# A change to a kernel

A Trainium2 kernel in raw Bass. Each change is traced through the code before it is run; then its result is given, and at the end why.

## The inputs

From the reference program:

~~~python
kernel_name = 'mk_conv_preact_d4_conv_nchw16_r4_758e38'
~~~

The reference program's inputs, by name, type and shape:

~~~text
x: float32 [8, 16, 128, 128]
L0_conv_weights: float32 [16, 16, 3, 3]
L0_conv_biases: float32 [16]
L2_conv_weight: float32 [16, 16, 3, 3]
L3_conv_K: float32 [3, 3, 16, 16]
~~~

## The kernel

This version passes the check below. Parts that the changes do not touch are left out, as marked.

~~~python
import concourse.bass as bass
import numpy as np
from concourse import mybir
from contextlib import ExitStack
B, C, H, W = 8, 16, 128, 128
G = 8
GC = C // G
EPS = 1e-5
TAPS = 3
WIN = 8
OUT_ROWS = WIN - TAPS + 1
NBLK = -(-H // OUT_ROWS)
LAST_ROW = H + 1 - WIN
OP = OUT_ROWS * C
FULL = (NBLK - 1) * OUT_ROWS
SPLIT_G = [(0, 4), (4, 4), (8, 4), (12, 4), (16, 4), (20, 2)]
NG = len(SPLIT_G)
WN = TAPS * OP
NMAT = 4
ROUNDS = C // (2 * NMAT)
NCHK = C // NMAT
STEPS = 5
# ... lines 23 to 35 left out
    row, ch = q // C, q % C
# ... lines 37 to 61 left out
def at(per, b, n=0):
    return b * per + n
# ... lines 64 to 67 left out
def build(nc, x, w0, b0, w2, w3, consts, y, rows_dram):
    f32, f32r = mybir.dt.float32, mybir.dt.float32r
    ALU, ACT, AX = mybir.AluOpType, mybir.ActivationFunctionType, mybir.AxisListType
    ctx = ExitStack()
    with ctx:
        def sb(name, shape, dt=f32):
            return ctx.enter_context(nc.sbuf_tensor(name, shape, dt))
        def pb(name, shape):
            return ctx.enter_context(nc.psum_tensor(name, shape, f32))
        def sem(name):
            return ctx.enter_context(nc.semaphore(name))
# ... lines 79 to 87 left out
        ones_mean = sb("ones_mean", [128, 128])
        ones_var = sb("ones_var", [128, 128])
# ... lines 90 to 96 left out
        class Conv:
            def __init__(self, name, weights, d=None):
# ... lines 99 to 112 left out
                self.s_sum = sem(f"sum_{name}_ready")
# ... lines 114 to 121 left out
                self.s_chain = sem(f"chain_{name}")
        class Lodger:
            def __init__(self, name, own, host):
                self.name, self.base = name, own.base
                self.win, self.d, self.out, self.w, self.scaled = host.win, host.d, host.out, host.w, host.scaled
                self.col = sb(f"col_{name}", [128, 16])
                self.mv = sb(f"mv_{name}", [128, 2, 2])
                self.bn = sb(f"bn_{name}", [128, NBLK // 3 + 1, 6])
                self.s_stat, self.s_sum, self.s_ve, self.s_sd = own.s_stat, own.s_sum, own.s_ve, own.s_sd
                self.s_fix, self.s_w, self.s_dh, self.s_dl = own.s_fix, own.s_w, own.s_dh, own.s_dl
                self.s_acc, self.s_out, self.s_chain = own.s_acc, own.s_out, own.s_chain
        cA, cC = Conv("A", w0), Conv("C", w2)
        cD = Conv("D", w3, cA.d)
        cA1 = Lodger("A1", cA, cC)
        s_pad = sem("pad_C_ready")
        bias = sb("bias", [OP, 1])
# ... lines 138 to 149 stand in the diff
        top = sb("top", [2 * C, 1])
        diag = sb("diag", [2 * C, 2 * C])
        norms = sb("norms", [128, C])
        scl = sb("scl", [128, 4, C])
        conv_ps = [pb(f"conv_ps{i}", [128, 4, W]) for i in range(2)]
        R_ps = [pb(f"R_ps{s}", [128, NMAT, 128]) for s in range(2)]
        V_ps = [pb(f"V_ps{s}", [128, NMAT, 128]) for s in range(2)]
        win_ps = pb("win_ps", [128, 512])
        row_ps = pb("row_ps", [128, 512])
# ... lines 159 to 162 left out
        sB_bn, sB_sum, sB_ve, sB_sd = (sem(f"rows_B_{n}") for n in ("stat", "sum", "var", "sqrt"))
        sC_bn, sC_sum, sC_ve, sC_sd = (sem(f"rows_C_{n}") for n in ("stat", "sum", "var", "sqrt"))
        s_chainB = sem("chain_B")
# ... lines 166 to 169 left out
        s_V0 = sem("V0_ready")
        s_abs = sem("abs_sums_ready")
        s_nT = sem("norms_transposed")
        s_dg = sem("diag_ready")
        s_nB = sem("norms_spread")
        s_sc = sem("scales_ready")
        s_V0s = sem("V0_scaled")
# ... lines 177 to 184 stand in the diff
        s_x2 = sem("x2_ready")
        s_ycol = sem("y_column_ready")
        s_y = sem("y_stored")
        s_yrow = sem("y_last_row_stored")
# ... lines 189 to 199 left out
        n_xs = NCHK + 2
# ... lines 201 to 220 left out
        def rows_from_windows(eng, b, g, done=s_x1, first=0):
            if g == first:
                wait(eng, s_keep, at(1, b))
                wait(eng, s_U, at(NCHK, b - 1, 2))
# ... lines 225 to 227 left out
            for k in range(k0, k0 + kn):
# ... lines 229 to 231 left out
                else:
                    first_row = FULL - (LAST_ROW + 1)
                    eng.dma_start(x1[FULL:H, :, :], out[first_row * C:OP, k, :]).then_inc(s_x1, 16)
        def store_x2(sp, b, ch):
            if ch == 0:
                wait(sp, cC.s_win, at(16 * n_x2, b))
            sp.wait_ge(s_x2, at(NCHK, b, ch + 1))
            cs = slice(NMAT * ch, NMAT * (ch + 1))
            sp.dma_start(rows_dram[1:H + 1, cs, :], x2[:, cs, :]).then_inc(s_xs, 16)
        def store_x2_edges(sp, b):
            sp.wait_ge(s_x2, at(NCHK, b, NCHK))
            sp.dma_start(rows_dram[0:1, :, :], x2[H - 1:H, :, :]).then_inc(s_xs, 16)
            sp.dma_start(rows_dram[H + 1:H + 2, :, :], x2[0:1, :, :]).then_inc(s_xs, 16)
# ... lines 245 to 309 left out
        class Chain:
            def __init__(self, eng, s, per, b, done=0):
                self.eng, self.s, self.per, self.b, self.n = eng, s, per, b, done
            def __call__(self, ins):
                self.n += 1
                ins.then_inc(self.s, 1)
                self.eng.wait_ge(self.s, at(self.per, self.b, self.n))
# ... lines 317 to 319 left out
        NWIN_1, NWIN_2, NWIN_3 = 3, 8, 5
        NWIN = NWIN_1 + NWIN_2 + NWIN_3 + 2
        def is_tail(c, b):
            return c is cD and isinstance(b, int) and b == B - 1
        def shares(dve, link, c, b, main, last):
            rows, j = (OP, 2) if is_tail(c, b) else (128, 0)
            link(dve.tensor_tensor(col(c, PART, rows=rows), last, share[0:rows, j + 1:j + 2], ALU.mult))
            dve.scalar_tensor_tensor(col(c, SUM, rows=rows), main, share[0:rows, j:j + 1],
                                     col(c, PART, rows=rows), ALU.mult, ALU.add).then_inc(c.s_stat, 1)
        def win_stats_1(dve, c, b, *parts):
            n, last = (n_x3 if c is cD else n_x), NBLK // 3
            tail = is_tail(c, b)
            rows, src = (OP, cC.out) if tail else (128, c.win)
            for part in parts:
                turn = b if c is cD or (isinstance(b, int) and b == 0) else b - 1
                if c is cA1 and part < 2:
                    dve.wait_ge(*((s_xsp1, 16 * n_xs_sp), (s_xpool1, 16 * n))[part])
                elif c is cA and part == 0:
                    dve.wait_ge(s_xsp, at(16 * n_xs_sp, turn, 16 * n_xs_sp))
                elif not tail and c is not cA1 and part == (1 if c is cA else 0):
                    dve.wait_ge(c.s_win, at(16 * n, turn, 16 * n))
                for j in (range(3), range(3, 6), range(6, last))[part]:
                    if tail:
                        dve.wait_ge(cC.s_out, at(NG, b, (3 * j + 2) // SPLIT_G[0][1] + 1))
                    dve.bn_stats(c.bn[0:rows, j, :], src[:, 3 * j:3 * j + 3, :])
                if part == 2:
                    link = Chain(dve, c.s_chain, NWIN, b)
                    link(dve.bn_stats(c.bn[0:rows, last, :], src[:, NBLK - 1, :]))
                    dve.memset(col(c, SPARE), 0.0)
                    dve.bn_aggr(c.mv[0:rows, 0, :], c.bn[0:rows, 0:last, :])
                    link(dve.bn_aggr(c.mv[0:rows, 1, :], c.bn[0:rows, last, :]))
                    shares(dve, link, c, b, c.mv[0:rows, 0, 0:1], c.mv[0:rows, 1, 0:1])
                    assert link.n == NWIN_1
        def win_stats_2(dve, c, b):
            link = Chain(dve, c.s_chain, NWIN, b, NWIN_1)
            rows = OP if is_tail(c, b) else 128
            dve.wait_ge(c.s_sum, at(2, b, 1))
            link(dve.tensor_copy(col(c, MEAN), win_ps[:, 0:1]))
            dev2 = col(c, DEV, 2, rows=rows)
            link(dve.tensor_scalar(dev2, c.mv[0:rows, :, 0], col(c, MEAN, rows=rows), None, ALU.subtract))
            link(dve.tensor_tensor(dev2, dev2, dev2, ALU.mult))
            link(dve.tensor_tensor(dev2, dev2, c.mv[0:rows, :, 1], ALU.add))
            shares(dve, link, c, b, col(c, DEV, rows=rows), col(c, DEV + 1, rows=rows))
            link(dve.tensor_scalar(col(c, ADD, 2), edge_drop, col(c, MEAN), None, ALU.mult))
            link(dve.tensor_scalar(col(c, NEG), col(c, MEAN), -1.0, None, ALU.mult))
            if is_tail(c, b):
                dve.wait_ge(s_tail[0], 16 * n_tail[0])
            first = dve.tensor_scalar(c.win[:, 0, :], c.win[:, 0, :], edge_keep[:, 0:1], col(c, ADD),
                                      ALU.mult, ALU.add)
            if is_tail(c, b):
                first.then_inc(s_first, 1)
            if c is not cD:
                link(dve.tensor_tensor(col(c, OUTB, rows=OP), col(c, MEAN, rows=OP), bias[:, :], ALU.add))
            else:
                link(dve.tensor_copy(col(c, OUTB), col(c, MEAN)))
            if is_tail(c, b):
                dve.wait_ge(s_first, 1)
                dve.memset(col(c, SPARE), 0.0).then_inc(c.s_fix, 1)
            else:
                last_window(dve, c).then_inc(c.s_fix, 1)
            assert link.n == NWIN_1 + NWIN_2
# ... lines 381 to 390 stand in the diff
            conv_weights(dve, Chain(dve, c.s_chain, NWIN, b, NWIN - 2), c, b, col(c, INV))
        def conv_weights(dve, link, c, b, inv):
            if c is not cA1:
                wait(dve, c.s_acc, at(NG, b))
            if c is cC and isinstance(b, int) and b == 0:
                dve.wait_ge(cA.s_acc, 2 * NG)
            link(dve.scalar_tensor_tensor(c.scaled[:, :], c.base[:, :], inv, residual, ALU.mult, ALU.add))
            link(dve.tensor_copy(c.w[:, 0, :], c.scaled[:, :]))
            dve.tensor_tensor(c.w[:, 1, :], c.scaled[:, :], c.w[:, 0, :].bitcast(f32), ALU.subtract)\
                .then_inc(c.s_w, 1)
        def low_parts(dve, c, b, g):
            k0, kn = SPLIT_G[g]
            dve.wait_ge(c.s_dh, at(NG, b, g + 1))
            dve.scalar_tensor_tensor(c.d[:, 1, k0:k0 + kn, 1:W + 1], c.win[:, k0:k0 + kn, :], col(c, MEAN),
                                     c.d[:, 0, k0:k0 + kn, 1:W + 1].bitcast(f32),
                                     ALU.subtract, ALU.subtract).then_inc(c.s_dl, 1)
        def high_parts(act, c, b, g):
            k0, kn = SPLIT_G[g]
            if c is cD:
                if isinstance(b, int) and b + 2 >= B:
                    act.wait_ge(cA.s_acc, at(NG, B))
                else:
                    act.wait_ge(cA.s_acc, at(NG, b + 2, g + 1))
            if is_tail(c, b) and g == 2:
                act.wait_ge(s_tail[1], 16 * n_tail[1])
            if is_tail(c, b) and g == 4:
                act.wait_ge(s_tail[2], 16 * n_tail[2])
            if is_tail(c, b) and g == 5:
                act.wait_ge(s_last, 1)
            if g == 0:
                act.wait_ge(c.s_fix, at(1, b, 1))
                if c is not cA1:
                    wait(act, c.s_acc, at(NG, b))
                if c is cC and isinstance(b, int) and b == 0:
                    act.wait_ge(cA.s_acc, 2 * NG)
                if c is cA:
                    wait(act, cD.s_acc, at(NG, b - 2))
                if c is cC:
                    act.wait_ge(c.s_win, at(16 * n_x2, b, 16 * n_x2))
            act.activation(c.d[:, 0, k0:k0 + kn, 1:W + 1], c.win[:, k0:k0 + kn, :], ACT.Identity,
                           bias=col(c, NEG)).then_inc(c.s_dh, 1)
        def win_mean(pe, c, b):
            rows = OP if is_tail(c, b) else 128
            pe.wait_ge(c.s_stat, at(2, b, 1))
            pe.matmul(win_ps[:, 0:1], same_group[0:rows, :], col(c, SUM, rows=rows), start=True, stop=True)\
                .then_inc(c.s_sum, 1)
        def win_var(pe, c, b):
            rows = OP if is_tail(c, b) else 128
            pe.wait_ge(c.s_stat, at(2, b, 2))
            pe.matmul(win_ps[:, 1:2], same_group[0:rows, :], col(c, SUM, rows=rows), start=True, stop=True)\
# ... lines 441 to 456 stand in the diff
                                   mean.unsqueeze(2).broadcast_to([128, G, 2]), ALU.subtract))
            link(dve.scalar_tensor_tensor(sq, d, float(GC * W // 2), d, ALU.mult, ALU.mult))
# ... lines 459 to 478 stand in the diff
            if g == 0:
                pe.wait_ge(c.s_w, at(1, b, 1))
            pe.wait_ge(c.s_dl, at(NG, b, g + 1))
            if c is cC:
                pe.wait_ge(s_pad, at(NG, b, g + 1))
            if beside and g < 2:
                pe.wait_ge(s_V0, at(NCHK, b + 1, 2 + g + 1))
            elif g >= 2:
                pe.wait_ge(c.s_out, at(NG, b, g - 1))
            elif prev is not None:
                pe.wait_ge(prev[0].s_out, at(NG, prev[1], NG - 1 + g))
            n = 0
            for dx in range(TAPS):
                for wp, dp in ((0, 0), (0, 1), (1, 0)):
                    ins = pe.matmul(conv_ps[g % 2][0:OP, 0:kn, :], c.w[:, wp, dx * OP:(dx + 1) * OP],
                                    c.d[:, dp, k0:k0 + kn, dx:dx + W], start=n == 0, stop=n == 8)
                    n += 1
            ins.then_inc(c.s_acc, 1)
        def conv_out(act, c, b, g):
            k0, kn = SPLIT_G[g]
            act.wait_ge(c.s_acc, at(NG, b, g + 1))
            if g == 0:
# ... lines 501 to 509 left out
                if c is cD:
                    wait(act, s_y, at(16 * n_y, b))
            wn = W - 1 if c is cD else W
            act.activation(c.out[:, k0:k0 + kn, 0:wn], conv_ps[g % 2][0:OP, 0:kn, 0:wn], ACT.Identity,
                           bias=col(c, OUTB, rows=OP)).then_inc(c.s_out, 1)
        def copy_column(pool, out, in_):
# ... lines 516 to 519 left out
            else:
                ones = ones.unsqueeze(2)
            return pool.tensor_tensor(out, in_, ones, ALU.mult)
        def y_column(pool, i):
# ... lines 524 to 537 stand in the diff
            if prev and nxt2:
                for g in SP_X:
                    load_x(sp, i + 2, g)
            store_x2(sp, i, 0)
# ... lines 542 to 549 left out
            for g in range(NG):
                load_x2(sp, i, g)
            if prev:
                store_y(sp, i - 1)
# ... lines 554 to 560 stand in the diff
            ins.then_inc(s_Gr, 1)
        def pe_norms(pe, b, prev, nxt):
            wait(pe, s_x2, at(NCHK, b))
            for ch in range(NCHK):
                if ch == NCHK - 1:
                    pe_gram(pe, b, 0)
                pe.wait_ge(s_DN, at(NCHK, b, ch + 1))
# ... lines 568 to 572 left out
                for m in range(NMAT):
                    ins = pe.transpose(T_ps[ch][:, m, :], DN[:, NMAT * ch + m, :], ident)
                ins.then_inc(s_T, 1)
            pe_gram(pe, b, 1)
            for g in range(NG):
                if nxt and prev and g == 1:
                    win_mean(pe, cA, b + 1)
                if prev:
                    conv_group(pe, cC, b - 1, g, None, True)
                if g == 2:
                    pe.wait_ge(s_abs, at(1, b, 1))
                    pe.transpose(row_ps[0:2 * C, 128:256], sums[:, :, :].rearrange("p a c -> p (a c)"), ident)\
                        .then_inc(s_nT, 1)
                if g == 3:
# ... lines 587 to 620 stand in the diff
                if prev and nxt and g == 2:
# ... lines 622 to 642 stand in the diff
            i = B - 1
            for g in range(NG):
                conv_group(pe, cC, i, g, (cD, i - 1))
            win_mean(pe, cD, i)
            win_var(pe, cD, i)
# ... lines 648 to 652 left out
        def act_norms(act, b, prev, nxt):
            for ch in range(NCHK):
                act.wait_ge(s_T, at(NCHK, b, ch + 1))
                act.activation(V[ch][:, :, :], T_ps[ch][:, :, :], ACT.Copy).then_inc(s_V0, 1)
            for g in range(NG):
                if prev and g < 2:
                    high_parts(act, cC, b - 1, 2 + 2 * g)
                    high_parts(act, cC, b - 1, 3 + 2 * g)
                if prev:
# ... lines 662 to 672 stand in the diff
            wait(act, s_xs, at(16 * n_xs, b))
            c1 = NMAT * NCHK // 2
# ... lines 675 to 709 stand in the diff
            high_parts(act, cC, i, 0)
            high_parts(act, cC, i, 1)
        def act_end(act):
            i = B - 1
            for g in range(2, NG):
                high_parts(act, cC, i, g)
            for g in range(NG):
                conv_out(act, cC, i, g)
            win_sqrt(act, cD, i)
            for g in range(NG):
                high_parts(act, cD, i, g)
# ... lines 721 to 727 stand in the diff
            for ch in range(NCHK):
                dve.wait_ge(s_DN, at(NCHK, b, ch + 1))
                dve.tensor_reduce(sums[:, 0, NMAT * ch:NMAT * (ch + 1)], DN[:, NMAT * ch:NMAT * (ch + 1), :],
                                  AX.X, ALU.add, apply_absolute_value=True)
            if prev:
                low_parts(dve, cC, b - 1, 2)
                low_parts(dve, cC, b - 1, 3)
            for ch in range(NCHK):
                dve.wait_ge(s_V0, at(NCHK, b, ch + 1))
                ins = dve.tensor_reduce(sums[:, 1, NMAT * ch:NMAT * (ch + 1)], V[ch][:, :, :],
                                        AX.X, ALU.add, apply_absolute_value=True)
            ins.then_inc(s_abs, 1)
            if prev:
                low_parts(dve, cC, b - 1, 4)
                low_parts(dve, cC, b - 1, 5)
            dve.wait_ge(s_nT, at(1, b, 1))
            link(dve.tensor_reduce(top[:, :], row_ps[0:2 * C, 128:256], AX.X, ALU.max))
            dve.tensor_scalar(diag[:, :], ident[0:2 * C, 0:2 * C], top[:, :], None, ALU.mult)\
                .then_inc(s_dg, 1)
            if nxt and prev:
# ... lines 748 to 788 stand in the diff
                                  U[ch][:, :, :], ALU.add).then_inc(s_x2, 1)
        def dve_rows_C_mean(dve, link, b):
            row_stats_2(dve, link, sC_bn, sC_sum, tC, b)
            link(dve.tensor_tensor(pick[:, 0, :], tC[:, 0, :], onehot, ALU.mult))
            link(dve.tensor_reduce(col(cC, MEAN), pick[:, 0, :], AX.X, ALU.add))
            dve.tensor_scalar(col(cC, NEG), col(cC, MEAN), -1.0, None, ALU.mult).then_inc(cC.s_fix, 1)
            link(dve.tensor_copy(col(cC, OUTB), col(cC, MEAN)))
        def dve_rows_C_weights(dve, link, b):
            row_stats_4(dve, link, sC_sd, tC, b)
            link(dve.tensor_tensor(pick[:, 1, :], tC[:, 1, :], onehot, ALU.mult))
            link(dve.tensor_reduce(col(cC, INV), pick[:, 1, :], AX.X, ALU.add))
            conv_weights(dve, link, cC, b, col(cC, INV))
            assert link.n == perRC, link.n
        def dve_rows_B_end(dve, link, b):
            row_stats_4(dve, link, sB_sd, tB, b)
            link(dve.tensor_tensor(tB[:, 4, :], tB[:, 2, :], tB[:, 1, :], ALU.mult))
            assert link.n == NROW_B, link.n
        def stationary(dve, c, dy):
# ... lines 807 to 809 left out
            dve.tensor_tensor(
                tmp if dy else base,
                c.compact[:, dy, :, :].unsqueeze(2).broadcast_to([128, TAPS, OUT_ROWS, C]),
                tap_mask[:, dy, :].unsqueeze(1).unsqueeze(3).broadcast_to([128, TAPS, OUT_ROWS, C]),
                ALU.mult).then_inc(s_toep, 1)
            dve.wait_ge(s_toep, n)
            if dy:
                dve.tensor_tensor(base, base, tmp, ALU.add).then_inc(s_toep, 1)
                dve.wait_ge(s_toep, n + 1)
# ... lines 819 to 840 stand in the diff
            dve_R0(dve, i, 3)
            if prev and nxt:
                win_stats_2(dve, cD, i - 1)
            if nxt2:
                win_stats_1(dve, cA, i + 2, 0)
            if prev and nxt:
                win_stats_3(dve, cD, i - 1)
# ... lines 848 to 898 stand in the diff
            if nxt:
                dve_rows_B_end(dve, link_B, i + 1)
            dve_rows_C_weights(dve, link, i)
            low_parts(dve, cC, i, 0)
            low_parts(dve, cC, i, 1)
        def dve_end(dve):
            for g in range(2, NG):
                low_parts(dve, cC, B - 1, g)
            win_stats_1(dve, cD, B - 1, 0, 1, 2)
            win_stats_2(dve, cD, B - 1)
            win_stats_3(dve, cD, B - 1)
            win_weights(dve, cD, B - 1)
            for g in range(NG):
# ... lines 912 to 916 left out
                low_parts(dve, cD, B - 1, g)
        def pool_DN(pool, b):
            pool.wait_ge(sB_bn, at(2, b, 2))
            wait(pool, s_Gr, at(NCHK, b))
            for ch in range(NCHK):
                gs = slice(ch * NMAT // GC, (ch + 1) * NMAT // GC)
                pool.tensor_tensor(
                    DN[:, NMAT * ch:NMAT * (ch + 1), :].rearrange("p (g a) w -> p g (a w)", a=GC),
                    x1[:, NMAT * ch:NMAT * (ch + 1), :].rearrange("p (g a) w -> p g (a w)", a=GC),
                    tB[:, 0, gs].unsqueeze(2).broadcast_to([128, NMAT // GC, GC * W]),
                    ALU.subtract).then_inc(s_DN, 1)
        def pool_pads(pool, b, *groups):
            for g in groups:
                k0, kn = SPLIT_G[g]
                pool.wait_ge(cC.s_dl, at(NG, b, g + 1))
                d = cC.d[:, :, k0:k0 + kn, :]
# ... lines 933 to 944 stand in the diff
            for ch in range(NCHK):
                pool.wait_ge(s_sc, at(1, i, 1))
# ... lines 947 to 964 stand in the diff
        def cycles(eng, cycle):
            cycle(eng, 0, False, True, True)
            cycle(eng, 1, True, True, True)
# ... lines 968 to 971 left out
        def load_taps(sp, c):
            sp.dma_start(c.compact[:, :, :, :].rearrange("p y x c -> p (y x c)"),
                         bass.AP(tensor=c.weights.tensor, offset=c.weights.offset,
                                 ap=[[0, WIN], [TAPS * TAPS * C, C], [1, TAPS * TAPS * C]]))\
                .then_inc(s_wld if c is cA else s_wrest, 16)
# ... lines 977 to 999 left out
        def _(pool):
# ... lines 1001 to 1003 left out
            pool.memset(ones_mean[:, :], 1.0 / (GC * W)).then_inc(s_init, 1)
            pool.memset(ones_var[:, :], 1.0 / (GC * H * W)).then_inc(s_init, 1)
# ... lines 1006 to 1116 left out
~~~

## The check

Each version is built for the chip and then run in the instruction-level simulator with its race detector on. The run must end, and the outputs must be finite and agree with the reference within bounds. A version can fail by a data race, a semaphore race, a deadlock, NaN or inf, wrong values, a read of memory that it has not written, or a refusal by the build. The simulator fills memory that was never written with NaN and refuses most reads of bytes that still belong to an earlier tile.

## Change 1, to the kernel above

~~~diff
--- before.py
+++ after.py
@@ -138,12 +138,13 @@
         x1 = sb("x1", [H, C, W])
         x2 = sb("x2", [H, C, W])
         DN = sb("DN", [H, C, W])
-        st = sb("st", [128, G, 6])
-        dev = sb("dev", [128, 2, G * 2])
+        stB, stC = sb("stB", [128, G, 6]), sb("stC", [128, G, 6])
+        devB, devC = sb("devB", [128, 2, G * 2]), sb("devC", [128, 2, G * 2])
         tB = sb("tB", [128, 6, G])
         tC = sb("tC", [128, 6, G])
         pick = sb("pick", [128, 2, G])
-        R = [[sb(f"R{s}{j}", [128, NMAT, 128]) for j in range(2)] for s in range(2)]
+        E, X, XX, S, T0 = ([sb(f"{n}{s}", [128, NMAT, 128]) for s in range(2)]
+                           for n in ("E", "X", "XX", "S", "T"))
         V = [sb(f"V{ch}", [128, NMAT, 128]) for ch in range(NCHK)]
         U = [sb(f"U{ch}", [128, NMAT, 128]) for ch in range(NCHK)]
         sums = sb("sums", [128, 2, C])
@@ -177,8 +178,14 @@
         s_R0 = sem("R0_ready")
         s_Rp = sem("R_product")
         s_Vp = sem("V_product")
-        s_R = sem("R_ready")
+        s_R = sem("powers_copied")
+        s_TW = sem("T_copied")
         s_V = sem("V_ready")
+        s_pair = sem("x_plus_xx_ready")
+        s_S = sem("S_ready")
+        s_Y = sem("Y_ready")
+        s_W = sem("W_ready")
+        s_UT = sem("T_added")
         s_U = sem("U_ready")
         s_keep = sem("x1_kept")
         s_xs = sem("x2_stored")
@@ -381,10 +388,13 @@
         def last_window(dve, c):
             return dve.tensor_scalar(c.win[:, NBLK - 1, :], c.win[:, NBLK - 1, :], edge_keep[:, 1:2],
                                      col(c, ADD + 1), ALU.mult, ALU.add)
-        def win_stats_3(dve, c, b):
-            link = Chain(dve, c.s_chain, NWIN, b, NWIN_1 + NWIN_2)
+        def win_ve(dve, c, b):
             dve.wait_ge(c.s_sum, at(2, b, 2))
             dve.tensor_scalar(col(c, VE), win_ps[:, 1:2], EPS, None, ALU.add).then_inc(c.s_ve, 1)
+        def win_stats_3(dve, c, b, ve=True):
+            link = Chain(dve, c.s_chain, NWIN, b, NWIN_1 + NWIN_2)
+            if ve:
+                win_ve(dve, c, b)
             dve.wait_ge(c.s_sd, at(1, b, 1))
             newton(dve, link, col(c, INV), col(c, VE), col(c, SD), col(c, T1), col(c, T2))
         def win_weights(dve, c, b):
@@ -441,16 +451,18 @@
                 .then_inc(c.s_sum, 1)
         NROW = 4 + 5
         def row_stats_1(dve, rows, s_bn, half):
+            st = stB if s_bn is sB_bn else stC
             for g in range(half * G // 2, (half + 1) * G // 2):
                 ins = dve.bn_stats(st[:, g, :], rows[:, GC * g:GC * (g + 1), :])
             if half == 1:
                 ins.then_inc(s_bn, 1)
         def row_stats_2(dve, link, s_bn, s_sum, t, b):
+            st, dev, ps = row_tiles(s_bn)
             mean = t[:, 0, :]
             halves = st[:, :, :].rearrange("p g (a t) -> p (g a) t", t=3)
             dve.wait_ge(s_bn, at(2, b, 1))
             dve.wait_ge(s_sum, at(2, b, 1))
-            link(dve.tensor_reduce(mean, row_ps[:, 0:2 * G].rearrange("p (g a) -> p g a", a=2), AX.X, ALU.add))
+            link(dve.tensor_reduce(mean, ps[:, 0:2 * G].rearrange("p (g a) -> p g a", a=2), AX.X, ALU.add))
             d, sq = dev[:, 0, :], dev[:, 1, :]
             link(dve.tensor_tensor(d.rearrange("p (g a) -> p g a", a=2),
                                    halves[:, :, 1].rearrange("p (g a) -> p g a", a=2),
@@ -459,20 +471,25 @@
             dve.tensor_tensor(sq, sq, halves[:, :, 2], ALU.add).then_inc(s_bn, 1)
         def row_stats_3(dve, link, s_sum, s_ve, t, b):
             dve.wait_ge(s_sum, at(2, b, 2))
-            link(dve.tensor_reduce(t[:, 4, :], row_ps[:, 2 * G:4 * G].rearrange("p (g a) -> p g a", a=2),
+            ps = row_ps if s_sum is sB_sum else win_ps[:, 128:256]
+            link(dve.tensor_reduce(t[:, 4, :], ps[:, 2 * G:4 * G].rearrange("p (g a) -> p g a", a=2),
                                    AX.X, ALU.add))
             dve.tensor_scalar(t[:, 2, :], t[:, 4, :], EPS, None, ALU.add).then_inc(s_ve, 1)
         def row_stats_4(dve, link, s_sd, t, b):
             dve.wait_ge(s_sd, at(1, b, 1))
             newton(dve, link, t[:, 1, :], t[:, 2, :], t[:, 3, :], t[:, 4, :], t[:, 5, :])
+        def row_tiles(s_bn):
+            return (stB, devB, row_ps) if s_bn is sB_bn else (stC, devC, win_ps[:, 128:256])
         def row_mean(pe, s_bn, s_sum, b):
+            st, dev, ps = row_tiles(s_bn)
             pe.wait_ge(s_bn, at(2, b, 1))
-            pe.matmul(row_ps[:, 0:2 * G], ones_mean[:, :],
+            pe.matmul(ps[:, 0:2 * G], ones_mean[:, :],
                       st[:, :, :].rearrange("p g (a t) -> p (g a) t", t=3)[:, :, 1],
                       start=True, stop=True).then_inc(s_sum, 1)
         def row_var(pe, s_bn, s_sum, b):
+            st, dev, ps = row_tiles(s_bn)
             pe.wait_ge(s_bn, at(2, b, 2))
-            pe.matmul(row_ps[:, 2 * G:4 * G], ones_var[:, :], dev[:, 1, :], start=True, stop=True)\
+            pe.matmul(ps[:, 2 * G:4 * G], ones_var[:, :], dev[:, 1, :], start=True, stop=True)\
                 .then_inc(s_sum, 1)
         def conv_group(pe, c, b, g, prev, beside=False):
             k0, kn = SPLIT_G[g]
@@ -524,14 +541,13 @@
             pool.wait_ge(cC.s_out, at(NG, i, NG))
             wait(pool, s_y, at(16 * n_y, i))
             copy_column(pool, cD.out[:, :, W - 1:W], cC.out[:, :, W - 1:W]).then_inc(s_ycol, 1)
-        per_R = NCHK * (STEPS - 1)
-        per_V = NCHK * (STEPS - 1)
-        per_Vp = NCHK * STEPS
+        per_P = 4 * NCHK
         T_ps = [V_ps[0], V_ps[1], conv_ps[0], conv_ps[1]]
-        def n_R(r, k, s):
-            return 2 * (STEPS - 1) * r + 2 * k + s + 1
-        def n_Vp(r, k, s):
-            return 2 * STEPS * r + 2 * k + s + 1
+        P_X, P_XX, P_UU, P_P = 0, 1, 2, 3
+        V_V, V_U, V_T, V_Z = 0, 1, 2, 3
+        C_X, C_XX, C_U, C_UU = 0, 1, 2, 3
+        def nth(r, k, s):
+            return 8 * r + 2 * k + s + 1
         def sp_cycle(sp, i, prev, nxt, nxt2):
             if prev:
                 windows_from_windows(sp, i - 1)
@@ -554,7 +570,7 @@
         def pe_gram(pe, b, ch):
             s = ch % 2
             if ch >= 2:
-                pe.wait_ge(s_R, at(per_R, b, n_R(0, STEPS - 2, s)))
+                pe.wait_ge(s_W, at(NCHK, b, s + 1))
             for m in range(NMAT):
                 ins = pe.matmul(R_ps[s][:, m, :], DN[:, NMAT * ch + m, :], DN[:, NMAT * ch + m, :],
                                 start=True, stop=True)
@@ -587,34 +603,65 @@
                     pe.wait_ge(s_dg, at(1, b, 1))
                     pe.matmul(row_ps[:, 256:256 + 2 * C], ones_all[0:2 * C, :], diag[:, :],
                               start=True, stop=True).then_inc(s_nB, 1)
-        def pe_step(pe, b, r, k):
+        def mm4(pe, out, left, right):
+            for m in range(NMAT):
+                ins = pe.matmul(out[:, m, :], left[:, m, :], right[:, m, :], start=True, stop=True)
+            return ins
+        def pe_V(pe, b, r, s):
+            ch = 2 * r + s
+            pe.wait_ge(s_V0s, at(NCHK, b, ch + 1))
+            if r == 0:
+                pe.wait_ge(s_V0, at(NCHK, b, ch + 1))
+            else:
+                pe.wait_ge(s_x2, at(NCHK, b, ch - 1))
+            mm4(pe, V_ps[s], E[s], U[ch]).then_inc(s_Vp, 1)
+        def pe_T(pe, b, r, s):
+            ch = 2 * r + s
+            pe.wait_ge(s_S, at(NCHK, b, ch + 1))
+            mm4(pe, V_ps[s], S[s], V[ch]).then_inc(s_Vp, 1)
+        def pe_P(pe, b, r, s):
+            ch = 2 * r + s
+            pe.wait_ge(s_R, at(per_P, b, nth(r, C_UU, s)))
+            pe.wait_ge(s_Y, at(NCHK, b, ch + 1))
+            mm4(pe, R_ps[s], X[s], XX[s]).then_inc(s_Rp, 1)
+        def pe_Z(pe, b, r, s):
+            ch = 2 * r + s
+            pe.wait_ge(s_W, at(NCHK, b, ch + 1))
+            pe.wait_ge(s_TW, at(NCHK, b, ch + 1))
+            mm4(pe, V_ps[s], XX[s], T0[s]).then_inc(s_Vp, 1)
+        def pe_round(pe, b, r, beside=None):
             for s in range(2):
-                ch = 2 * r + s
-                Rk = R[s][(k + r) % 2]
-                if k == 0:
-                    pe.wait_ge(s_R0, at(NCHK, b, ch + 1))
-                    pe.wait_ge(s_V0, at(NCHK, b, ch + 1))
-                    if r > 0:
-                        pe.wait_ge(s_x2, at(NCHK, b, ch - 1))
-                else:
-                    pe.wait_ge(s_R, at(per_R, b, n_R(r, k - 1, s)))
-                if k < STEPS - 1:
-                    for m in range(NMAT):
-                        ins = pe.matmul(R_ps[s][:, m, :], Rk[:, m, :], Rk[:, m, :], start=True, stop=True)
-                    ins.then_inc(s_Rp, 1)
-                elif r + 1 < ROUNDS:
-                    pe_gram(pe, b, ch + 2)
-                if k > 0:
-                    pe.wait_ge(s_V, at(per_V, b, n_R(r, k - 1, s)))
-                for m in range(NMAT):
-                    ins = pe.matmul(V_ps[s][:, m, :], Rk[:, m, :], V[ch][:, m, :], start=True, stop=True)
-                ins.then_inc(s_Vp, 1)
+                pe.wait_ge(s_R0, at(NCHK, b, 2 * r + s + 1))
+                mm4(pe, R_ps[s], E[s], E[s]).then_inc(s_Rp, 1)
+            pe_V(pe, b, r, 0)
+            pe_V(pe, b, r, 1)
+            for s in range(2):
+                pe.wait_ge(s_R, at(per_P, b, nth(r, C_X, s)))
+                mm4(pe, R_ps[s], X[s], X[s]).then_inc(s_Rp, 1)
+            for s in range(2):
+                pe.wait_ge(s_R, at(per_P, b, nth(r, C_XX, s)))
+                pe.wait_ge(s_V, at(NCHK, b, 2 * r + s + 1))
+                mm4(pe, V_ps[s], X[s], XX[s]).then_inc(s_Vp, 1)
+            for s in range(2):
+                pe.wait_ge(s_R, at(per_P, b, nth(r, C_U, s)))
+                mm4(pe, R_ps[s], E[s], E[s]).then_inc(s_Rp, 1)
+            pe_T(pe, b, r, 0)
+            pe_P(pe, b, r, 0)
+            pe_P(pe, b, r, 1)
+            pe_T(pe, b, r, 1)
+            if beside:
+                beside()
+            pe_Z(pe, b, r, 0)
+            if r + 1 < ROUNDS:
+                pe_gram(pe, b, 2)
+            pe_Z(pe, b, r, 1)
+            if r + 1 < ROUNDS:
+                pe_gram(pe, b, 3)
         def pe_cycle(pe, i, prev, nxt, nxt2):
             pe_norms(pe, i, prev, nxt)
             if nxt and prev:
                 win_var(pe, cA, i + 1)
-            for k in range(STEPS):
-                pe_step(pe, i, 0, k)
+            pe_round(pe, i, 0)
             for g in range(NG):
                 if prev and nxt:
                     conv_group(pe, cA, i + 1, g, (cC, i - 1))
@@ -622,21 +669,19 @@
                     win_mean(pe, cD, i - 1)
                 if prev and nxt and g == 4:
                     win_var(pe, cD, i - 1)
-            for k in range(STEPS):
-                pe_step(pe, i, 1, k)
-                if not nxt and k == 0:
-                    win_mean(pe, cD, i - 1)
-                if not nxt and k == 1:
-                    win_var(pe, cD, i - 1)
-                if nxt and k == (3 if prev else 4):
+            def last_window_stats():
+                win_mean(pe, cD, i - 1)
+                win_var(pe, cD, i - 1)
+            pe_round(pe, i, 1, None if nxt else last_window_stats)
+            for g in range(NG):
+                if nxt and (g == 2 if prev else g == 0):
                     row_mean(pe, sB_bn, sB_sum, i + 1)
-            if nxt:
-                row_var(pe, sB_bn, sB_sum, i + 1)
-            for g in range(NG):
                 if prev:
                     conv_group(pe, cD, i - 1, g, (cA, i + 1) if nxt else (cC, i - 1))
                 if g == 2:
                     row_mean(pe, sC_bn, sC_sum, i)
+                if nxt and g == 3:
+                    row_var(pe, sB_bn, sB_sum, i + 1)
                 if g == 3:
                     row_var(pe, sC_bn, sC_sum, i)
         def pe_end(pe):
@@ -662,11 +707,19 @@
                     conv_out(act, cC, b - 1, g)
                 if nxt and prev and g >= 3:
                     high_parts(act, cA, b + 1, g - 3)
-        def act_step(act, b, r, k, s):
-            act.wait_ge(s_Rp, at(per_R, b, n_R(r, k, s)))
-            if k > 0:
-                act.wait_ge(s_Vp, at(per_Vp, b, n_Vp(r, k - 1, s)))
-            act.activation(R[s][(k + 1 + r) % 2][:, :, :], R_ps[s][:, :, :], ACT.Copy).then_inc(s_R, 1)
+        def act_power(act, b, r, k, s):
+            ch = 2 * r + s
+            if k == C_U:
+                act.wait_ge(s_Vp, at(per_P, b, nth(r, V_U, s)))
+                act.activation(E[s][:, :, :], V_ps[s][:, :, :], ACT.Copy).then_inc(s_R, 1)
+            else:
+                act.wait_ge(s_Rp, at(per_P, b, nth(r, (P_X, P_XX, None, P_UU)[k], s)))
+                if k == C_UU:
+                    act.wait_ge(s_pair, at(NCHK, b, ch + 1))
+                act.activation((X, XX, None, X)[k][s][:, :, :], R_ps[s][:, :, :], ACT.Copy).then_inc(s_R, 1)
+        def act_T(act, b, r, s):
+            act.wait_ge(s_Vp, at(per_P, b, nth(r, V_T, s)))
+            act.activation(T0[s][:, :, :], V_ps[s][:, :, :], ACT.Copy).then_inc(s_TW, 1)
         def win_sqrt(act, c, b):
             act_sqrt(act, c.s_ve, c.s_sd, col(c, SD), col(c, VE), b)
         def keep_x1(act, b):
@@ -675,35 +728,44 @@
             act.activation(x2[:, c1:C, :], x1[:, c1:C, :], ACT.Copy).then_inc(s_keep, 1)
         def act_cycle(act, i, prev, nxt, nxt2):
             act_norms(act, i, prev, nxt)
-            for k in range(STEPS - 1):
-                act_step(act, i, 0, k, 0)
-                act_step(act, i, 0, k, 1)
+            for k in range(4):
+                act_power(act, i, 0, k, 0)
+                act_power(act, i, 0, k, 1)
                 if nxt and prev and k == 0:
                     win_sqrt(act, cA, i + 1)
                     high_parts(act, cA, i + 1, 3)
-                if nxt and prev and k == 1:
-                    high_parts(act, cA, i + 1, 4)
-                    high_parts(act, cA, i + 1, 5)
-                if k == 2:
-                    keep_x1(act, i)
+            keep_x1(act, i)
+            act_T(act, i, 0, 0)
+            if nxt and prev:
+                high_parts(act, cA, i + 1, 4)
+            act_T(act, i, 0, 1)
+            if nxt and prev:
+                high_parts(act, cA, i + 1, 5)
             for g in range(NG):
                 if nxt and prev:
                     conv_out(act, cA, i + 1, g)
                 if nxt and prev and g == 4:
                     win_sqrt(act, cD, i - 1)
-            for k in range(STEPS - 1):
-                act_step(act, i, 1, k, 0)
-                act_step(act, i, 1, k, 1)
-                if prev:
-                    if k == 2 and not nxt:
-                        win_sqrt(act, cD, i - 1)
-                    if k >= 1:
-                        high_parts(act, cD, i - 1, 2 * k - 2)
-                        high_parts(act, cD, i - 1, 2 * k - 1)
+            for k in range(4):
+                act_power(act, i, 1, k, 0)
+                act_power(act, i, 1, k, 1)
+                if prev and nxt and k == 0:
+                    high_parts(act, cD, i - 1, 0)
+            if prev and nxt:
+                high_parts(act, cD, i - 1, 1)
+            act_T(act, i, 1, 0)
+            if prev and nxt:
+                high_parts(act, cD, i - 1, 2)
+            act_T(act, i, 1, 1)
+            if prev and not nxt:
+                win_sqrt(act, cD, i - 1)
+            for g in range(NG):
+                if prev and (g > 2 or not nxt):
+                    high_parts(act, cD, i - 1, g)
             for g in range(NG):
                 if prev:
                     conv_out(act, cD, i - 1, g)
-                if nxt and g == 0:
+                if nxt and g == 3:
                     act_sqrt(act, sB_ve, sB_sd, tB[:, 3, :], tB[:, 2, :], i + 1)
                 if g == 3:
                     act_sqrt(act, sC_ve, sC_sd, tC[:, 3, :], tC[:, 2, :], i)
@@ -721,7 +783,7 @@
             for g in range(NG):
                 conv_out(act, cD, i, g)
         NROW_B = NROW + 1
-        perB = NROW_B + 5
+        perB = NROW_B + 4
         perRC = NROW + 7
         def dve_norms(dve, b, prev, nxt):
             link = Chain(dve, s_chainB, perB, b, NROW_B)
@@ -748,41 +810,41 @@
                 win_stats_2(dve, cA, b + 1)
             dve.wait_ge(s_nB, at(1, b, 1))
             link(dve.tensor_copy(norms[:, :], row_ps[:, 256:256 + C]))
-            link(dve.tensor_tensor(scl[:, 0, :], norms[:, :], row_ps[:, 256 + C:256 + 2 * C], ALU.mult))
+            link(dve.scalar_tensor_tensor(scl[:, 0, :], norms[:, :], -1.0, row_ps[:, 256 + C:256 + 2 * C],
+                                          ALU.mult, ALU.mult))
             link(dve.reciprocal(scl[:, 1, :], scl[:, 0, :]))
             dve_R0(dve, b, 0)
-            link(dve.tensor_tensor(scl[:, 2, :].rearrange("p (g a) -> p g a", a=GC),
-                                   scl[:, 1, :].rearrange("p (g a) -> p g a", a=GC),
-                                   tB[:, 4, :].unsqueeze(2).broadcast_to([128, G, GC]), ALU.mult))
-            dve.tensor_scalar(scl[:, 3, :], scl[:, 2, :], -1.0, None, ALU.mult).then_inc(s_sc, 1)
+            dve.scalar_tensor_tensor(scl[:, 2, :].rearrange("p (g a) -> p g a", a=GC),
+                                     scl[:, 1, :].rearrange("p (g a) -> p g a", a=GC), -1.0,
+                                     tB[:, 4, :].unsqueeze(2).broadcast_to([128, G, GC]),
+                                     ALU.mult, ALU.mult).then_inc(s_sc, 1)
             dve_R0(dve, b, 1)
         def dve_R0(dve, b, ch):
             s = ch % 2
             dve.wait_ge(s_Gr, at(NCHK, b, ch + 1))
-            if ch >= 2:
-                dve.wait_ge(s_Vp, at(per_Vp, b, n_Vp(0, STEPS - 2, s)))
             for m in range(NMAT):
-                ins = dve.scalar_tensor_tensor(R[s][ch // 2][:, m, :], R_ps[s][:, m, :],
+                ins = dve.scalar_tensor_tensor(E[s][:, m, :], R_ps[s][:, m, :],
                                                scl[:, 1, NMAT * ch + m:NMAT * ch + m + 1], ident,
-                                               ALU.mult, ALU.subtract)
+                                               ALU.mult, ALU.add)
             ins.then_inc(s_R0, 1)
         def dve_step(dve, b, r, k, s):
             ch = 2 * r + s
-            dve.wait_ge(s_Vp, at(per_Vp, b, n_Vp(r, k, s)))
             if k == 0:
-                dve.wait_ge(s_V0s, at(NCHK, b, ch + 1))
-                if ch == 0:
-                    dve.wait_ge(s_sc, at(1, b, 1))
-                for m in range(NMAT):
-                    ins = dve.scalar_tensor_tensor(V[ch][:, m, :], V_ps[s][:, m, :],
-                                                   scl[:, 3, NMAT * ch + m:NMAT * ch + m + 1],
-                                                   U[ch][:, m, :], ALU.mult, ALU.add)
-                ins.then_inc(s_V, 1)
-            elif k < STEPS - 1:
-                dve.wait_ge(s_V, at(per_V, b, n_R(r, k - 1, s)))
-                dve.tensor_tensor(V[ch][:, :, :], V_ps[s][:, :, :], V[ch][:, :, :], ALU.add).then_inc(s_V, 1)
+                dve.wait_ge(s_Vp, at(per_P, b, nth(r, V_V, s)))
+                dve.tensor_tensor(V[ch][:, :, :], V_ps[s][:, :, :], U[ch][:, :, :], ALU.add).then_inc(s_V, 1)
+            elif k == 1:
+                dve.wait_ge(s_pair, at(NCHK, b, ch + 1))
+                dve.wait_ge(s_R, at(per_P, b, nth(r, C_U, s)))
+                dve.tensor_tensor(S[s][:, :, :], V_ps[s][:, :, :], S[s][:, :, :], ALU.add).then_inc(s_S, 1)
+            elif k == 2:
+                dve.wait_ge(s_R, at(per_P, b, nth(r, C_UU, s)))
+                dve.tensor_tensor(XX[s][:, :, :], R_ps[s][:, :, :], E[s][:, :, :], ALU.add).then_inc(s_Y, 1)
+            elif k == 3:
+                dve.wait_ge(s_Rp, at(per_P, b, nth(r, P_P, s)))
+                dve.tensor_tensor(XX[s][:, :, :], R_ps[s][:, :, :], XX[s][:, :, :], ALU.add).then_inc(s_W, 1)
             else:
-                dve.wait_ge(s_U, at(NCHK, b, ch + 1))
+                dve.wait_ge(s_Vp, at(per_P, b, nth(r, V_Z, s)))
+                dve.wait_ge(s_UT, at(NCHK, b, ch + 1))
                 if ch == 0:
                     wait(dve, s_xs, at(16 * n_xs, b))
                 dve.tensor_tensor(x2[:, NMAT * ch:NMAT * (ch + 1), :], V_ps[s][:, :, :],
@@ -819,22 +881,25 @@
         def dve_cycle(dve, i, prev, nxt, nxt2):
             dve_norms(dve, i, prev, nxt)
             if nxt and prev:
+                win_ve(dve, cA, i + 1)
                 low_parts(dve, cA, i + 1, 0)
                 low_parts(dve, cA, i + 1, 1)
+                win_stats_3(dve, cA, i + 1, False)
             for k in range(STEPS):
                 for s in range(2):
                     dve_step(dve, i, 0, k, s)
                     if not prev and 1 <= k < 1 + TAPS:
                         step = 2 * (k - 1) + s
                         stationary(dve, (cC, cD)[step // TAPS], step % TAPS)
-                    if nxt and (k, s) == (0, 1) and prev:
-                        win_stats_3(dve, cA, i + 1)
-                    if nxt and (k, s) == (1, 0) and prev:
-                        win_weights(dve, cA, i + 1)
-                    if nxt and prev and (1, 1) <= (k, s) <= (3, 0):
-                        low_parts(dve, cA, i + 1, 2 * k + s - 1)
-                    if prev and (k, s) == (3, 1):
-                        win_stats_1(dve, cD, i - 1, 0)
+                    if nxt and prev:
+                        if (k, s) == (0, 1):
+                            win_weights(dve, cA, i + 1)
+                        if (k, s) in ((2, 1), (3, 1)):
+                            low_parts(dve, cA, i + 1, k)
+                        if k == 4:
+                            low_parts(dve, cA, i + 1, 4 + s)
+            if prev:
+                win_stats_1(dve, cD, i - 1, 0)
             if prev and nxt:
                 win_stats_1(dve, cD, i - 1, 1, 2)
             dve_R0(dve, i, 2)
@@ -848,51 +913,51 @@
                 win_weights(dve, cD, i - 1)
             if not nxt:
                 win_stats_1(dve, cD, i - 1, 1, 2)
+            if nxt2:
+                win_stats_1(dve, cA, i + 2, 1)
             for k in range(STEPS):
                 for s in range(2):
                     dve_step(dve, i, 1, k, s)
-                    if nxt2 and (k, s) in ((0, 1), (1, 0)):
-                        win_stats_1(dve, cA, i + 2, 1 + k)
-                    if not prev and (k, s) == (3, 0):
+                    if nxt2 and (k, s) == (0, 1):
+                        win_stats_1(dve, cA, i + 2, 2)
+                    if not prev and (k, s) == (3, 1):
                         dve.wait_ge(s_x1, x1_moved(i + 2))
                         dve.wait_ge(s_x1_pool, 2 * 16 * n_x1_pool)
                         row_stats_1(dve, x1, sB_bn, 0)
-                    if not prev and (k, s) == (3, 1):
+                    if not prev and (k, s) == (4, 0):
                         row_stats_1(dve, x1, sB_bn, 1)
                     if prev and nxt and (k, s) == (1, 1):
                         dve.wait_ge(s_x1, x1_moved(i + 2))
                         row_stats_1(dve, x1, sB_bn, 0)
-                    if prev and nxt and (k, s) == (2, 0):
-                        row_stats_1(dve, x1, sB_bn, 1)
-                    if not nxt and (k, s) == (1, 0):
-                        win_stats_2(dve, cD, i - 1)
-                    if not nxt and (k, s) == (2, 1):
-                        win_stats_3(dve, cD, i - 1)
-                    if not nxt and (k, s) == (3, 0):
-                        win_weights(dve, cD, i - 1)
-                    if prev and (k, s) == (2, 1):
+                    if prev and nxt and (k, s) == (2, 1):
                         low_parts(dve, cD, i - 1, 0)
                     if prev and nxt and (k, s) == (3, 1):
-                        link_B = Chain(dve, s_chainB, perB, i + 1)
-                        row_stats_2(dve, link_B, sB_bn, sB_sum, tB, i + 1)
-                    if prev and (k, s) == (3, 1):
                         low_parts(dve, cD, i - 1, 1)
-                    if prev and (k, s) == (4, 0):
-                        low_parts(dve, cD, i - 1, 2)
-            if not prev:
+                    if prev and nxt and (k, s) == (4, 0):
+                        row_stats_1(dve, x1, sB_bn, 1)
+                    if not nxt and (k, s) == (3, 1):
+                        win_stats_2(dve, cD, i - 1)
+                    if not nxt and (k, s) == (4, 0):
+                        win_stats_3(dve, cD, i - 1)
+            if prev and not nxt:
+                win_weights(dve, cD, i - 1)
+                low_parts(dve, cD, i - 1, 0)
+                low_parts(dve, cD, i - 1, 1)
+            dve.wait_ge(s_x2, at(NCHK, i, NCHK))
+            row_stats_1(dve, x2, sC_bn, 0)
+            if prev:
+                low_parts(dve, cD, i - 1, 2)
+            row_stats_1(dve, x2, sC_bn, 1)
+            if nxt:
                 link_B = Chain(dve, s_chainB, perB, i + 1)
                 row_stats_2(dve, link_B, sB_bn, sB_sum, tB, i + 1)
-                dve.wait_ge(sB_bn, at(2, i + 1, 2))
-            dve.wait_ge(s_x2, at(NCHK, i, NCHK))
-            row_stats_1(dve, x2, sC_bn, 0)
-            if nxt:
-                row_stats_3(dve, link_B, sB_sum, sB_ve, tB, i + 1)
-            row_stats_1(dve, x2, sC_bn, 1)
             if prev:
                 low_parts(dve, cD, i - 1, 3)
                 low_parts(dve, cD, i - 1, 4)
             link = Chain(dve, s_chainC, perRC, i)
             dve_rows_C_mean(dve, link, i)
+            if nxt:
+                row_stats_3(dve, link_B, sB_sum, sB_ve, tB, i + 1)
             if prev:
                 low_parts(dve, cD, i - 1, 5)
             row_stats_3(dve, link, sC_sum, sC_ve, tC, i)
@@ -933,12 +998,20 @@
                 copy_column(pool, d[:, :, :, 0:1], d[:, :, :, W:W + 1].bitcast(f32))
                 copy_column(pool, d[:, :, :, W + 1:W + 2], d[:, :, :, 1:2].bitcast(f32)).then_inc(s_pad, 1)
         def pool_add(pool, b, ch):
-            pool.wait_ge(s_V, at(per_V, b, n_R(ch // 2, STEPS - 2, ch % 2)))
+            pool.wait_ge(s_V, at(NCHK, b, ch + 1))
             if ch == 2:
                 pool.wait_ge(s_keep, at(1, b, 1))
             kept = x1 if ch < 2 else x2
             pool.tensor_tensor(U[ch][:, :, :], V[ch][:, :, :], kept[:, NMAT * ch:NMAT * (ch + 1), :],
                                ALU.add).then_inc(s_U, 1)
+        def pool_T(pool, b, ch):
+            pool.wait_ge(s_TW, at(NCHK, b, ch + 1))
+            pool.wait_ge(s_U, at(NCHK, b, ch + 1))
+            pool.tensor_tensor(U[ch][:, :, :], U[ch][:, :, :], T0[ch % 2][:, :, :], ALU.add).then_inc(s_UT, 1)
+        def pool_pair(pool, b, ch):
+            r, s = ch // 2, ch % 2
+            pool.wait_ge(s_R, at(per_P, b, nth(r, C_XX, s)))
+            pool.tensor_tensor(S[s][:, :, :], X[s][:, :, :], XX[s][:, :, :], ALU.add).then_inc(s_pair, 1)
         def pool_cycle(pool, i, prev, nxt, nxt2):
             if prev:
                 pool_pads(pool, i - 1, 2, 3, 4, 5)
@@ -947,18 +1020,26 @@
                 pool.tensor_tensor(U[ch][:, :, :], V[ch][:, :, :],
                                    scl[:, 2, NMAT * ch:NMAT * (ch + 1)].unsqueeze(2)
                                    .broadcast_to([128, NMAT, 128]), ALU.mult).then_inc(s_V0s, 1)
+            pool_pair(pool, i, 0)
+            pool_pair(pool, i, 1)
             if prev:
                 y_column(pool, i - 1)
             pool_add(pool, i, 0)
             pool_add(pool, i, 1)
+            pool_T(pool, i, 0)
+            pool_T(pool, i, 1)
             if not prev:
                 for g in POOL_ROWS:
                     rows_from_windows(pool, i + 1, g, s_x1_pool, POOL_ROWS[0])
             elif nxt2:
                 for g in POOL_X:
                     load_x(pool, i + 2, g)
+            pool_pair(pool, i, 2)
+            pool_pair(pool, i, 3)
             pool_add(pool, i, 2)
             pool_add(pool, i, 3)
+            pool_T(pool, i, 2)
+            pool_T(pool, i, 3)
             if nxt:
                 pool_DN(pool, i + 1)
             pool_pads(pool, i, 0, 1)
~~~

### Trace

1. Hunks in order.
   - Tiles: `st`/`dev` split into B and C copies; `R` gives way to `E, X, XX, S, T0` (ten 2 KiB tiles for four).
   - Semaphores: `s_TW, s_pair, s_S, s_Y, s_W, s_UT` are new.
   - `win_ve` is split out of `win_stats_3`.
   - Row statistics C move to `win_ps[:, 128:256]`.
   - Counters become `per_P = 16` and `nth`.
   - `pe_gram` waits `s_W`; `pe_step` becomes `pe_round`, and the PE tail is reordered.
   - ACT gets `act_power` and `act_T`.
   - `perB` drops by one, `scl` changes sign, and `dve_step` is rewritten.
   - The DVE order changes; `pool_T` and `pool_pair` are added.

2. Space. Net growth is 6 × 2 KiB plus 320 bytes. `x1, x2, DN` are 24 KiB, `V, U` 16, three windows and three outs about 67, two `d` about 45, weights about 14, the new tiles 20, small ones under 8. That is under 200 KiB of about 208, an estimate because some shapes are left out. PSUM tiles are unchanged at eight banks.

3. Counters, r=0. PE increments `s_Rp` as X 1,2; XX 3,4; UU 5,6; P 7,8. It increments `s_Vp` as V 1,2; U 3,4; T 5,6 (`pe_T` 0, then 1); Z 7,8. ACT increments `s_R` as C_X 1,2; C_XX 3,4; C_U 5,6; C_UU 7,8. `nth(r,k,s) = 8r+2k+s+1` matches all three, and r=1 ends at 16 = `per_P`. Each semaphore has one incrementing engine.

4. Is the algebra the same? The old product with `STEPS = 5` sums powers 0..31. Now `V = (1+E)V'`, `S = E²+E⁴+E⁶`, `T0 = S·V` gives powers 2..7. `E[s]` becomes E⁶, `X[s]` becomes E¹², Y = E⁶+E¹², P = E¹²·Y = E¹⁸+E²⁴, W = P+Y. Z = W·T0 gives 8..13, 14..19, 20..25, 26..31. With `V` and `T0` inside `U`, the sum is 0..31. The left operands are symmetric, so the transpose in a matmul is harmless.

5. Signs. `scl0` is negated, so `scl1 = -1/n`, and `R_ps*scl1 + ident` is I−G/n. `scl2` multiplies by −1.0 and is positive again. Scaling now comes before the product by E instead of after it. Norms and row statistics come from all-ones matmuls, so every partition holds the same factor and it commutes.

6. The chain in `dve_norms` now has four links: top, norms, scl0, reciprocal. `perB = NROW_B + 4` agrees. `scl2` reads `scl1` after its link wait; Pool reads it behind `s_sc`.

7. Could ACT overwrite `E[s]` while PE reads it? C_U waits V_U, which PE issues after both E matmuls; the Trainium skill's page "TensorE: Matmul & The Clock Gate" states that matmuls complete in program order. `X[s]` is overwritten at C_UU after `s_pair` and P_UU, hence after Pool and the U matmul. DVE overwrites `XX[s]` after C_UU, which already includes `s_pair`. Both reads are ordered.

8. PSUM readers. `V_ps[s]` after U is read by ACT C_U, then by DVE step 1, which waits C_U; T waits `s_S`. `R_ps[s]` after UU is read by ACT, then by DVE step 2; P waits both `s_R` and `s_Y`. Gram 2 and 3 wait `s_W` 1 and 2. T is released by `s_TW` before Z, and Z by `s_x2` before the next `pe_V`.

9. Round turnover. Does `act_T(1,0)` overwrite `T0[0]` under `pool_T(0)`? `pe_V(1,0)` waits `s_x2 >= 1`, whose DVE add waited `s_UT` 1; s=1 needs 2. `S[s]` is rewritten by `pool_pair` after C_XX of round 1, past T of round 0 on PE. U is rewritten by `pool_add` after `s_V`, hence after `pe_V` and DVE's read. `pool_T` waits `s_U`, so the Pool read-after-write is covered. Across cycles, PE opens with `wait(pe, s_x2, at(NCHK, b))`, which carries the Pool and ACT reads.

10. Can PE write bank `win_ps` while DVE reads row C values? The skill's PSUM page makes any same bank and quadrant overlap a collision. `win_mean(cA, i+1)` runs at norms g=1, and its `s_stat` was set during cycle i-1 round 1, before `row_stats_3` of C. That wait alone leaves a gap. PE has first passed `conv_group(cC, i-1, 0)`, which waits `cC.s_w`, incremented in `dve_rows_C_weights` after that read. The gap is shut. `win_var` cA waits statistic 2, after the mean copy; `win_mean` cD waits a statistic made after `win_ve`; row C mean waits `sC_bn`, after the cD reads; row C variance waits `sC_bn` 2, after the mean read.

11. `row_ps`: B mean follows round 1, past the norms reads; B variance waits `sB_bn` 2; the next sums transpose waits `s_abs`, after `row_stats_3` on DVE.

12. Liveness, middle cycle, head. `win_ve` needs `win_var`, issued before round 0. `win_stats_3` needs `win_sqrt`, after C_X, which needs only R0. Low 4 and 5 need ACT highs after `act_T`, which need only T. DVE's part 1 wait for cA windows now stands before round 1, while Pool's `load_x` stands before `pool_pair(2)` and needs no round 1 result. The SP lines around it are partly left out; the printed ones show no dependence on those two early steps.

13. Liveness, tail. PE conv cD 0 and 1 need low 0 and 1, done in the loop. B mean at g=2 needs half 1, done at (4,0). DVE does low 2, then the B mean read, lows 3 and 4, then C mean, which PE issues after conv 2. At g=3 PE does conv 3, B variance, C variance; ACT's square roots follow `conv_out` 3. Of the outs, conv 5 needs only 0..3. No circle forms.

14. Cycle 0: B mean at g=0 follows DVE's half 1 at (4,0); the removed `sB_bn` wait is implied by `s_sum` 2. Cycle 7: `last_window_stats` sits before Z(0). `win_var` needs `win_stats_2` at (3,1), which needs P(1), already issued. `win_stats_3` at (4,0) needs ACT `win_sqrt` after `act_T(1,1)`, and T(1) is already issued. The order is consistent.

15. Operands: Pool's new adds touch SBUF only; each DVE add has one PSUM input; `row_tiles` is defined before any call runs. The riskiest new access is row C in `win_ps` beside cA's `win_mean`, closed by `pe.wait_ge(c.s_w, at(1, b, 1))` in the cC group before it. The forecast is a pass; the remaining doubt is in omitted load and startup lines.

Verdict before the run: it passes the check (chance of passing: 85 in 100).

### Result

The version passed the check.

## Why change 1 passed

A near version failed with a data race:

~~~text
PsumBankConflict: PSUM bank conflict (core 0): PE WRITE(row_ps) and the earlier DVE READ(row_ps) both use PSUM bank 7, partitions 0-31, and nothing orders them: the earlier instruction is DVE instruction #199 and engine PE is only synchronized with DVE instructions through #198.
Prior Instruction I-2386 : DVE TensorReduce wait:S[rows_B_sum]>=3 out=[dt.float32@tB_set:[[48, 128], [1, 8]]] in=[dt.float32@row_ps_set:[[512, 128], [2, 8], [1, 2]]] op=AluOpType.add axis=AxisListType.X  update:S[chain_B]++1
[cut]
~~~

From that version to this one (the hunks that bear on the fault; one other is left out):

~~~diff
--- before.py
+++ after.py
@@ -458,10 +458,10 @@
                 ins.then_inc(s_bn, 1)
         def row_stats_2(dve, link, s_bn, s_sum, t, b):
-            st, dev, o = row_tiles(s_bn)
+            st, dev, ps = row_tiles(s_bn)
             mean = t[:, 0, :]
             halves = st[:, :, :].rearrange("p g (a t) -> p (g a) t", t=3)
             dve.wait_ge(s_bn, at(2, b, 1))
             dve.wait_ge(s_sum, at(2, b, 1))
-            link(dve.tensor_reduce(mean, row_ps[:, o:o + 2 * G].rearrange("p (g a) -> p g a", a=2), AX.X, ALU.add))
+            link(dve.tensor_reduce(mean, ps[:, 0:2 * G].rearrange("p (g a) -> p g a", a=2), AX.X, ALU.add))
             d, sq = dev[:, 0, :], dev[:, 1, :]
             link(dve.tensor_tensor(d.rearrange("p (g a) -> p g a", a=2),
@@ -472,6 +472,6 @@
         def row_stats_3(dve, link, s_sum, s_ve, t, b):
             dve.wait_ge(s_sum, at(2, b, 2))
-            o = 0 if s_sum is sB_sum else 4 * G
-            link(dve.tensor_reduce(t[:, 4, :], row_ps[:, o + 2 * G:o + 4 * G].rearrange("p (g a) -> p g a", a=2),
+            ps = row_ps if s_sum is sB_sum else win_ps[:, 128:256]
+            link(dve.tensor_reduce(t[:, 4, :], ps[:, 2 * G:4 * G].rearrange("p (g a) -> p g a", a=2),
                                    AX.X, ALU.add))
             dve.tensor_scalar(t[:, 2, :], t[:, 4, :], EPS, None, ALU.add).then_inc(s_ve, 1)
@@ -480,15 +480,15 @@
             newton(dve, link, t[:, 1, :], t[:, 2, :], t[:, 3, :], t[:, 4, :], t[:, 5, :])
         def row_tiles(s_bn):
-            return (stB, devB, 0) if s_bn is sB_bn else (stC, devC, 4 * G)
+            return (stB, devB, row_ps) if s_bn is sB_bn else (stC, devC, win_ps[:, 128:256])
         def row_mean(pe, s_bn, s_sum, b):
-            st, dev, o = row_tiles(s_bn)
+            st, dev, ps = row_tiles(s_bn)
             pe.wait_ge(s_bn, at(2, b, 1))
-            pe.matmul(row_ps[:, o:o + 2 * G], ones_mean[:, :],
+            pe.matmul(ps[:, 0:2 * G], ones_mean[:, :],
                       st[:, :, :].rearrange("p g (a t) -> p (g a) t", t=3)[:, :, 1],
                       start=True, stop=True).then_inc(s_sum, 1)
         def row_var(pe, s_bn, s_sum, b):
-            st, dev, o = row_tiles(s_bn)
+            st, dev, ps = row_tiles(s_bn)
             pe.wait_ge(s_bn, at(2, b, 2))
-            pe.matmul(row_ps[:, o + 2 * G:o + 4 * G], ones_var[:, :], dev[:, 1, :], start=True, stop=True)\
+            pe.matmul(ps[:, 2 * G:4 * G], ones_var[:, :], dev[:, 1, :], start=True, stop=True)\
                 .then_inc(s_sum, 1)
         def conv_group(pe, c, b, g, prev, beside=False):
~~~

The easiest break is at the cycle tail, where rows B and C overlap. DVE issues `row_stats_1(dve, x2, sC_bn, 1)` and then `row_stats_2(dve, link_B, ...)`. PE's `row_mean` for C waits only for `sC_bn`, so it may write while DVE still reads B's mean.

In this version `row_tiles` returns `row_ps` for B and `win_ps[:, 128:256]` for C, so that pair touches different banks. B's own `row_var` waits for the second `sB_bn`, which follows the mean read in DVE's chain. In `win_ps`, cA's next `win_mean` follows a cC group that waited for `c.s_w`, raised after C's reads.

The near version put C in `row_ps` at `4 * G`: other columns of the same bank. Its message names the reader, a TensorReduce waiting `rows_B_sum>=3`, which is `at(2, 1, 1)` in `row_stats_2`. PE was synchronized only through DVE #198, and the reader is #199. The PE instruction is cut off; C's `row_mean` is the likely writer, since its `sC_bn` wait covers exactly the DVE work before that read.

The deciding rule is the PSUM page's: two engines on one bank and quadrant collide even at disjoint columns. The message applies it to bank 7.

The trace in hindsight. The forecast was right. Steps 10 and 11 decided it: they take `win_ps` and `row_ps` one at a time and find what orders each writer they name after the reads before it; step 11 leaves out the norms matmul into `row_ps`, which waits for `s_dg`. They do not spell out the B-read beside C-write pair that failed in the near version; the split they rely on removes it. The counts recheck: 16 increments per cycle on `s_R`, `s_Rp` and `s_Vp`, four links in `dve_norms`, powers 0..31. Step 2 estimated space with some shapes left out, and step 12 rested on partly omitted SP lines. The result settles both doubts for the build and the simulator; a chip run is not run.

To carry over. When a change lets two statistics chains overlap, check every PE write against the other chain's DVE reads by PSUM bank and quadrant, not by columns. A wait that covers one chain's inputs does not cover a read that DVE issues just after them.
